# A change to a kernel

A Trainium2 kernel in raw Bass. Each change is traced through the code before it is run; then its result is given, and at the end why.

## The inputs

From the reference program:

~~~python
kernel_name = 'mk_xattn_ffn_d1_seqx_r8_51f745'
~~~

The reference program's inputs, by name, type and shape:

~~~text
x: float32 [8, 128, 512]
ctx_4096: float32 [8, 128, 512]
L0_xattn_Wq: float32 [512, 4096]
L0_xattn_bq: float32 [4096]
L0_xattn_Wkv: float32 [512, 2048]
L0_xattn_bkv: float32 [2048]
L0_xattn_Wo: float32 [4096, 512]
L0_xattn_bo: float32 [512]
L0_ffn_W_base: float32 [512, 512]
L0_ffn_b_base: float32 [512]
L0_ffn_lora_A: float32 [16, 8, 512]
L0_ffn_lora_B: float32 [16, 512, 8]
L0_ffn_router_W: float32 [16, 512]
L0_ffn_router_b: float32 [16]
L0_ffn_domain_prior: float32 [16]
L0_ffn_active: int32 [4]
~~~

## The kernel

This version passes the check below. Parts that the changes do not touch are left out, as marked.

~~~python
from contextlib import ExitStack
import concourse.bass as bass
from concourse import mybir
F32 = mybir.dt.float32
F32R = mybir.dt.float32r
I32 = mybir.dt.int32
ALU = mybir.AluOpType
ACT = mybir.ActivationFunctionType
AX_X = mybir.AxisListType.X
P = 128
B = 8
HID = 512
C = HID // P
G = 8
H = 4
UNITS = G * B
HALF = B // 2 * P
E_TOT, E_ACT, RANK = 16, 4, 8
ER, JR = E_TOT * RANK, E_ACT * RANK
STACK = 3 * JR
SCALE = float(P) ** -0.5
EPS = 1e-5
# ... lines 23 to 52 stand in the diff
    with stack:
        def sb(name, shape, dt=F32, within=stack):
            return within.enter_context(nc.sbuf_tensor(name, shape, dt))
        def ps(name, shape):
            return stack.enter_context(nc.psum_tensor(name, shape, F32))
        def sem(name):
            return stack.enter_context(nc.semaphore(name))
# ... lines 60 to 76 left out
        prior_eps = sb("prior_eps", [P, 1])
        exp_ahead = sb("exp_ahead", [P, 1])
# ... lines 79 to 89 left out
        log_prior = sb("log_prior", [P, E_ACT])
        gate_bias = sb("gate_bias", [P, E_ACT])
# ... lines 92 to 96 left out
        with ExitStack() as early:
            ctx_raw = sb("ctx_raw", [P, B, C, P], within=early)
        raw_q = sb("raw_q", [P, H, C, P])
        sum_q = sb("sum_q", [P, 2, 4, 2, P])
# ... lines 101 to 111 stand in the diff
            kst = sb("kst", [P, 2, HALF], within=first)
            norm_x = sb("norm_x", [P, 2, HID], within=first)
# ... lines 114 to 133 stand in the diff
        x2_lo = [xn_lo[:, 4 + i, 0, :].rearrange("p (c n) -> p c n", c=C) for i in range(2)]
        b_stack = wq_hi[0:STACK, 0:2, :, :].rearrange("p s c n -> p (s c n)")
# ... lines 136 to 141 left out
        k_kept = nc.dram_tensor("k_kept", (G, P, B * P), F32, kind="Internal").ap()
        vhi_kept = nc.dram_tensor("vhi_kept", (G, P, B, P), F32, kind="Internal").ap()
        vlo_kept = nc.dram_tensor("vlo_kept", (G, P, B, P), F32, kind="Internal").ap()
        score_ps = ps("score_ps", [P, H * P])
        pt_ps = ps("pt_ps", [P, H * P])
        att_ps = ps("att_ps", [P, H * P])
        out_ps = ps("out_ps", [P, HID])
        qx_ps = ps("qx_ps", [P, 2, HALF])
        qy_ps = ps("qy_ps", [P, 2, HALF])
        job_ps = [score_ps[:, :], pt_ps[:, :], att_ps[:, :], out_ps[:, :]]
        small_in, ffn_in, bo_in, base_in = (sem(n) for n in ("small_in", "ffn_in", "bo_in", "base_in"))
# ... lines 153 to 158 left out
        vhi_spilled = [sem(f"vhi_spilled{i}") for i in range(2)]
        vlo_spilled = [sem(f"vlo_spilled{i}") for i in range(2)]
        k_spilled = [sem(f"k_spilled{i}") for i in range(2)]
        k_in = [sem(f"k_in{i}") for i in range(2)]
        v_in = [sem(f"v_in{i}") for i in range(2)]
# ... lines 164 to 166 left out
        ctx_hi_done, ctx_lo_early, ctx_lo_late = sem("ctx_hi_done"), sem("ctx_lo_early"), sem("ctx_lo_late")
        wv_hi_done, wv_lo_first, wv_lo_second = sem("wv_hi_done"), sem("wv_lo_first"), sem("wv_lo_second")
        wk_hi_done, wk_lo_done = sem("wk_hi_done"), sem("wk_lo_done")
        v_done, k_done = sem("v_done"), sem("k_done")
        vhi_stored, vlo_stored, k_stored = sem("vhi_stored"), sem("vlo_stored"), sem("k_stored")
# ... lines 172 to 174 left out
        xhi_stored, xlo_stored = sem("xhi_stored"), sem("xlo_stored")
        prior_picked, prior_logged, gate_bias_done = (sem(n) for n in (
            "prior_picked", "prior_logged", "gate_bias_done"))
        bo_added = sem("bo_added")
        sum_step, wq_hi_done, wq_lo_done = sem("sum_step"), sem("wq_hi_done"), sem("wq_lo_done")
        q_done, qx_stored, qy_stored = sem("q_done"), sem("qx_stored"), sem("qy_stored")
        scored, maxed, exped, inverted, normed = (sem(n) for n in (
            "scored", "maxed", "exped", "inverted", "normed"))
        transposed, pthi_stored, ptlo_stored = sem("transposed"), sem("pthi_stored"), sem("ptlo_stored")
        attended, othi_stored, otlo_stored = sem("attended"), sem("othi_stored"), sem("otlo_stored")
        projected, y_added = sem("projected"), sem("y_added")
        wo_hi_done, wo_lo_done = sem("wo_hi_done"), sem("wo_lo_done")
        az_done, az_stored, bsel_done, bsel_hi, bsel_stored = (sem(n) for n in (
            "az_done", "az_stored", "bsel_done", "bsel_hi", "bsel_stored"))
        x2t_stored, x2hi_stored, x2lo_stored = sem("x2t_stored"), sem("x2hi_stored"), sem("x2lo_stored")
        lora_in_done, gate_step, gate_exped = sem("lora_in_done"), sem("gate_step"), sem("gate_exped")
# ... lines 191 to 198 stand in the diff
            return (turn if 0 <= turn < B else None), (mix if 0 <= mix < B else None)
        def unit(u):
            return 0 <= u < UNITS
        ALL_SLOTS = range(FIRST_SLOT, UNITS + 2)
        LAST = UNITS - B
        @block.sync
        def _(sp):
# ... lines 206 to 211 left out
            def load_wk(g):
                if g >= 2:
                    sp.wait_ge(wk_lo_done, g - 1)
                sp.dma_start(raw_k[:, g % 2, :, :], wk[g, :, :, :]).then_inc(rawk_in[g % 2], 16)
            def load_x(j):
                b = ROWS[j]
                sp.dma_start(y[:, b, :], x[:, b, :]).then_inc(x_in[j], 16)
            def spill_v(m):
# ... lines 220 to 226 left out
                sp.dma_start(vlo_kept[where, :, b, :].rearrange("g p n -> p g n"),
                             vst_lo[:, m % 2, :].bitcast(F32).rearrange("p (g n) -> p g n", g=H)
                             ).then_inc(vlo_spilled[m % 2], 16)
            def spill_k(m):
                g, half = divmod(m, 2)
                sp.wait_ge(k_stored, m + 1)
# ... lines 233 to 239 stand in the diff
                if g:
                    sp.wait_ge(wo_lo_done, H * (g - 1) + h + 1)
                sp.dma_start(raw_o[:, h, :], wo[H * g + h, :, :]).then_inc(rawo_in[h], 16)
            def load_kv(g):
                for i in range(2):
                    s = g // H
                    sp.wait_ge(k_spilled[i], 16 * (g + 1))
                    sp.wait_ge(vhi_spilled[i], 16 * H * (s + 1))
# ... lines 248 to 258 stand in the diff
            for b in range(1, B):
                load_ctx(b)
            load_wk(0)
# ... lines 262 to 265 left out
            sp.dma_start(bias_k[:, :], bk).then_inc(small_in, 16)
            sp.dma_start(bias_v[:, :], bv).then_inc(small_in, 16)
            load_wk(1)
# ... lines 269 to 305 stand in the diff
            for g in range(1, G):
                if g + 1 < G:
# ... lines 308 to 325 left out
        def _(pool):
# ... lines 327 to 334 left out
            def minus(dst, a, b):
                return nc.gpsimd.tensor_tensor(dst, a, b, ALU.subtract)
# ... lines 337 to 340 left out
            def low_k(g):
                pool.wait_ge(wk_hi_done, g + 1)
                minus(wk_lo[:, g % 2, :, :], raw_k[:, g % 2, :, :], wk_hi[:, g % 2, :, :].bitcast(F32)).then_inc(wk_lo_done, 1)
# ... lines 344 to 347 left out
            def power(first, count, seen):
                pool.wait_ge(eps_added, seen)
                nc.gpsimd.tensor_tensor(rstd[:, first:first + count], var_eps[:, first:first + count],
                                        minus_half[:, 0:count], ALU.pow).then_inc(rstd_done, 1)
            def add_bo(j):
                if j == 0:
                    pool.wait_ge(bo_in, 16)
                pool.wait_ge(rows_normed, j + 1)
                b = ROWS[j]
                nc.gpsimd.tensor_tensor(y[:, b, :], y[:, b, :], bo_all[:, :], ALU.add).then_inc(bo_added, 1)
            def x_low(i):
                cols = slice(i * P, (i + 1) * P)
                pool.wait_ge(xhi_stored, 3 * i + 1)
                minus(xn_lo[:, 0:2, :, cols], xt[:, 0, :, :].rearrange("p (k c) n -> p k c n", k=2),
                      xn_hi[:, 0:2, :, cols].bitcast(F32)).then_inc(xlo_stored, 1)
                pool.wait_ge(xhi_stored, 3 * i + 2)
                minus(xn_lo[:, 2, :, cols], xt[:, 1, 2:4, :], xn_hi[:, 2, :, cols].bitcast(F32)).then_inc(xlo_stored, 1)
                pool.wait_ge(xhi_stored, 3 * i + 3)
                minus(xn_lo[:, 3:7, :, cols], xt_sum[:, :, :, :], xn_hi[:, 3:7, :, cols].bitcast(F32)).then_inc(xlo_stored, 1)
            def sums(g, pair):
                i = PAIR[pair]
                one, two = raw_q[:, 2 * i, :, :], raw_q[:, 2 * i + 1, :, :]
                s = [sum_q[:, i, k, :, :] for k in range(4)]
                at = 8 * g + 4 * i
# ... lines 372 to 378 stand in the diff
                minus(s[1], s[0], one[:, 0:2, :]).then_inc(sum_step, 1)
                pool.wait_ge(sum_step, at + 3)
# ... lines 381 to 387 stand in the diff
                    src = raw_q[:, 2 * PAIR[pair] + h, c:c + 2, :]
                else:
                    src = sum_q[:, PAIR[pair], SUM_BLOCK[prod], :, :]
                minus(wq_lo[:, n % RING, :, :], src, wq_hi[:, n % RING, :, :].bitcast(F32)).then_inc(wq_lo_done, 1)
            def low_o(g, h):
                pool.wait_ge(wo_hi_done, H * g + h + 1)
                minus(wo_lo[:, h, :], raw_o[:, h, :], wo_hi[:, h, :].bitcast(F32)).then_inc(wo_lo_done, 1)
# ... lines 395 to 432 stand in the diff
                    n = NQ * g + i + RING
                    if n < NQ * G:
                        if n % NQ in (0, 3):
# ... lines 436 to 452 left out
        def _(act):
            def copy(dst, src):
                return nc.scalar.activation(dst, src, ACT.Copy)
# ... lines 456 to 464 left out
            def high_k(g):
                act.wait_ge(rawk_in[g % 2], 16 * (g // 2 + 1))
                if g >= 2:
                    act.wait_ge(k_done, 2 * (g - 1))
                copy(wk_hi[:, g % 2, :, :], raw_k[:, g % 2, :, :]).then_inc(wk_hi_done, 1)
            def store_v(m):
                act.wait_ge(v_done, m + 1)
# ... lines 472 to 483 stand in the diff
                if j >= 2:
                    act.wait_ge(xlo_stored, 3 * (j // 2))
                copy(xt[:, j % 2, :, :], qx_ps[:, j % 2, :].rearrange("p (c n) -> p c n", c=C)).then_inc(xt_stored, 1)
            def split_x(i):
                cols = slice(i * P, (i + 1) * P)
                act.wait_ge(xt_stored, 2 * i + 2)
                copy(xn_hi[:, 0:2, :, cols], xt[:, 0, :, :].rearrange("p (k c) n -> p k c n", k=2)).then_inc(xhi_stored, 1)
                copy(xn_hi[:, 2, :, cols], xt[:, 1, 2:4, :]).then_inc(xhi_stored, 1)
                act.wait_ge(xt_summed, 4 * i + 4)
# ... lines 493 to 499 stand in the diff
                    h, c = RAW_BLOCK[prod]
                    act.wait_ge(rawq_in[2 * PAIR[pair] + h], 16 * (g + 1))
                    src = raw_q[:, 2 * PAIR[pair] + h, c:c + 2, :]
                else:
                    act.wait_ge(sum_step, 8 * g + 4 * PAIR[pair] + 4)
                    src = sum_q[:, PAIR[pair], SUM_BLOCK[prod], :, :]
                copy(wq_hi[:, n % RING, :, :], src).then_inc(wq_hi_done, 1)
            def high_o(g, h):
                act.wait_ge(rawo_in[h], 16 * (g + 1))
                if g:
# ... lines 510 to 520 stand in the diff
            def exps(u):
                par = u % 2
                act.wait_ge(maxed, u + 1)
                for h in range(H):
                    last = nc.scalar.activation(prob[:, par, h, :], score_ps[:, h * P:(h + 1) * P], ACT.Exp,
                                                bias=neg_max[:, par, h:h + 1],
# ... lines 527 to 544 left out
            store_v(1)
# ... lines 546 to 595 stand in the diff
                src = qx_ps[:, 0, :].rearrange("p (c n) -> p c n", c=C)
                copy(x2_t, src).then_inc(x2t_stored, 1)
                copy(x2_hi[b % 2], src).then_inc(x2hi_stored, 1)
# ... lines 599 to 602 left out
            def store_zat(b):
                act.wait_ge(za_turned, b + 1)
                copy(za_stack[:, :], qx_ps[0:STACK, 1, 0:P]).then_inc(za_hi, 1)
            for u in ALL_SLOTS:
# ... lines 607 to 624 stand in the diff
                if u >= 0 and u % B == B - 1 and u < LAST:
                    for h in range(H):
                        high_o(u // B + 1, h)
                if turn is not None:
                    turn_x2(turn)
# ... lines 630 to 640 stand in the diff
        def _(dve):
            def selectors():
                dve.wait_ge(small_in, 6 * 16)
# ... lines 644 to 669 left out
            def minus(dst, a, b):
                return nc.vector.tensor_tensor(dst, a, b, ALU.subtract)
            def ctx_low(b):
                dve.wait_ge(ctx_hi_done, b + 1)
                cols = slice(b * P, (b + 1) * P)
                minus(ctx_lo[:, :, cols], ctx_raw[:, b, :, :], ctx_hi[:, :, cols].bitcast(F32)).then_inc(ctx_lo_early, 1)
            def low_v(i):
                dve.wait_ge(wv_hi_done, i + 1)
                cs = slice(2 * i, 2 * i + 2)
                minus(wv_lo[:, cs, :], raw_v[:, cs, :], wv_hi[:, cs, :].bitcast(F32)).then_inc(wv_lo_first, 1)
            def v_low(m):
# ... lines 681 to 687 stand in the diff
                for i in range(count):
                    dve.wait_ge(stats_done, seen + i + 1)
                    nc.vector.bn_aggr(mean_var[:, first + i, :], stats[:, first + i, :]).then_inc(aggr_done, 1)
# ... lines 691 to 697 left out
            def pair_stats(i):
                for j in (2 * i, 2 * i + 1):
                    dve.wait_ge(x_in[j], 16)
                    row_stats(j, ROWS[j])
                row_aggr(2 * i, 2, 2 * i)
            def first_norm(j):
                if j >= 2:
                    dve.wait_ge(rows_turned, j - 1)
                row_norm(norm_x[:, j % 2, :], j, ROWS[j], j // 2 + 1)
            def x_sums(i):
                one, two = xt[:, 0, :, :], xt[:, 1, :, :]
                t = [xt_sum[:, k, :, :] for k in range(4)]
                dve.wait_ge(xt_stored, 2 * i + 2)
                minus(t[0], two[:, 0:2, :], one[:, 0:2, :]).then_inc(xt_summed, 1)
                minus(t[2], two[:, 2:4, :], two[:, 0:2, :]).then_inc(xt_summed, 1)
                dve.wait_ge(xt_summed, 4 * i + 1)
                minus(t[1], two[:, 2:4, :], t[0]).then_inc(xt_summed, 1)
                dve.wait_ge(xt_summed, 4 * i + 3)
                minus(t[3], one[:, 2:4, :], t[1]).then_inc(xt_summed, 1)
# ... lines 717 to 731 left out
            def ot_low(t):
                dve.wait_ge(othi_stored, t + 1)
                nc.vector.scalar_tensor_tensor(ot_lo[:, t % 2, :], att_ps[:, :], bias_v[:, t // B:t // B + 1],
                                               ot_hi[:, t % 2, :].bitcast(F32), ALU.add,
                                               ALU.subtract).then_inc(otlo_stored, 1)
            def add_y(u):
                b = u % B
# ... lines 739 to 750 stand in the diff
                    dve.wait_ge(scored, B * (g - 1) + 4)
                nc.vector.scalar_tensor_tensor(dst, qy_ps[:, k, :], SCALE, other, ALU.mult,
                                               ALU.add).then_inc(qy_stored, 1)
            ctx_low(0)
            low_v(0)
# ... lines 756 to 788 stand in the diff
                minus(x2_lo[b % 2], x2_t, x2_hi[b % 2].bitcast(F32)).then_inc(x2lo_stored, 1)
# ... lines 790 to 814 left out
            for u in ALL_SLOTS:
                turn, mix = ffn_batches(u)
                late = u % B == 0
# ... lines 818 to 829 stand in the diff
                if turn is not None:
# ... lines 831 to 838 left out
                if mix is not None:
                    dve.wait_ge(ffn_done, mix + 1)
                    dve.wait_ge(base_added, mix + 1)
                    nc.vector.tensor_tensor(y[:, mix, :], qy_ps[:, mix % 2, :], y[:, mix, :],
# ... lines 843 to 849 stand in the diff
                if turn is not None:
                    gate_logits(turn)
                if LAST <= u < UNITS:
# ... lines 853 to 866 left out
        def _(pe):
            def three(dst, terms, start=True, stop=True, onto=False):
                n = len(terms)
                for i, (s_hi, s_lo, m_hi, m_lo) in enumerate(terms):
                    nc.tensor.matmul(dst, s_hi, m_hi, start=start and i == 0, stop=False, skip_group_check=onto)
                    nc.tensor.matmul(dst, s_hi, m_lo, start=False, stop=False, skip_group_check=onto)
                    ins = nc.tensor.matmul(dst, s_lo, m_hi, start=False, stop=stop and i == n - 1, skip_group_check=onto)
                return ins
# ... lines 875 to 886 stand in the diff
                    cols = slice(b * P, (b + 1) * P)
                    if s == 0:
                        pe.wait_ge(*((ctx_lo_early, b + 1) if b < 4 else (ctx_lo_late, b - 3)))
# ... lines 890 to 896 stand in the diff
            def turn_rows(src, dst):
                for c in range(C):
                    ins = nc.tensor.transpose(dst[:, c * P:(c + 1) * P], src[:, c * P:(c + 1) * P], ident[:, :])
                ins.then_inc(rows_turned, 1)
            def first_turn(j):
                pe.wait_ge(rows_normed, j + 1)
                if j >= 2:
# ... lines 904 to 910 stand in the diff
                    pe.wait_ge(qx_stored, x_count(g - 1, pair, 4))
                if prod in (6, 7, 4):
                    pe.wait_ge(qx_stored, x_count(g, pair, {6: 1, 7: 6, 4: 7}[prod]))
# ... lines 914 to 917 left out
                bank = qx_ps[:, k, :] if prod in SUM_X else qy_ps[:, k, :]
# ... lines 919 to 921 left out
            def scores(v):
                g, b = divmod(v, B)
                if b == 0:
                    pe.wait_ge(k_in[g % 2], 16 * (g // 2 + 1))
                    pe.wait_ge(qx_stored, x_count(g, "b", 4))
# ... lines 927 to 944 stand in the diff
            def attend(t):
                g, b = divmod(t, B)
# ... lines 947 to 962 stand in the diff
                    cols = slice(h * P, (h + 1) * P)
                    for i, (s, m) in enumerate(((ot_hi, wo_hi), (ot_hi, wo_lo), (ot_lo, wo_hi))):
                        ins = nc.tensor.matmul(out_ps[:, :], s[:, par, cols], m[:, h, :],
                                               start=(h == 0 and i == 0), stop=(h == H - 1 and i == 2))
                    ins.then_inc(projected, 1)
# ... lines 968 to 980 stand in the diff
                                               sel_e[:, :], start=True, stop=True)
                    ins.then_inc(prior_picked, 1)
# ... lines 983 to 999 stand in the diff
                    nc.tensor.matmul(qx_ps[:, 1, at:at + JR], la_raw[:, cols],
                                     sel_r[:, 0, :], start=True, stop=True)
# ... lines 1002 to 1008 stand in the diff
                pe.wait_ge(x2t_stored, b + 1)
                pe.wait_ge(az_stored, 1)
                for c in range(C):
                    ins = nc.tensor.matmul(qx_ps[:, 1, 0:JR + E_ACT], x2_t[:, c, :], az[:, c, :],
# ... lines 1013 to 1037 left out
            for u in ALL_SLOTS:
# ... lines 1039 to 1043 left out
                if mix is not None:
                    base_high(mix)
                    turn_za(mix)
# ... lines 1047 to 1052 stand in the diff
                    attend(u + 1)
# ... lines 1054 to 1057 left out
                if unit(u):
# ... lines 1059 to 1064 stand in the diff
    import numpy as np
# ... lines 1066 to 1102 left out
~~~

## The check

Each version is built for the chip and then run in the instruction-level simulator with its race detector on. The run must end, and the outputs must be finite and agree with the reference within bounds. A version can fail by a data race, a semaphore race, a deadlock, NaN or inf, wrong values, a read of memory that it has not written, or a refusal by the build. The simulator fills memory that was never written with NaN and refuses most reads of bytes that still belong to an earlier tile. The race detector takes semaphore waits and drains, with what follows from them, as order. Queue order serves between TensorE's matmuls and transposes, except in the row-tile case below; on another engine it does not order a compute instruction's write after an earlier compute instruction's read, whatever the distance. It also counts as data races, when nothing orders them, two engines on one PSUM bank and 32-partition quadrant, reads included; two matmuls from different row tiles of one tiling mode into one bank and quadrant; and two Pool instructions in which different Q7 cores both read or both write the same 16 partitions, the cores being counted from each operand's start partition. A wait on an engine's compute instruction covers its earlier compute instructions. Most reads of SBUF or PSUM bytes last written under another tensor's name are refused, padding included.

## Change 1, to the kernel above

~~~diff
--- before.py
+++ after.py
@@ -23,30 +23,46 @@
 PRIOR_EPS = 1e-12
 LORA_SCALING = 16.0 / 8.0
 WARM_UP = 12
-JOBS = ([("v", b) for b in range(B)] + [("k", n) for n in range(G)]
-        + [("v", B + b) for b in range(B)] + [("k", G + n) for n in range(G)])
+JOBS = ([("v", b) for b in range(B)] + [("k", n) for n in range(4)]
+        + [job for n in range(B) for job in (("v", B + n), ("k", 4 + n))] + [("k", n) for n in range(12, 16)])
 JOB_AT = {job: n for n, job in enumerate(JOBS)}
+EARLY_JOBS = 28
+JOB_BANK = [n % 4 for n in range(EARLY_JOBS)] + [2, 3, 2, 3]
+LATE_JOBS = {-2: (28, 29), -1: (30, 31)}
 ROWS = [0, 4, 1, 5, 2, 6, 3, 7]
-PRODUCTS = [("a", 1), ("a", 2), ("a", 6), ("b", 1), ("a", 7), ("b", 2), ("a", 4), ("b", 6),
-            ("a", 5), ("b", 7), ("b", 4), ("a", 3), ("b", 5), ("b", 3)]
-SLOTS = [0, 0, 1, 1, 2, 2, 3, 3, 4, 4, 5, 5, 6, 7]
-NQ = len(PRODUCTS)
+TURNS = {10: 0, 13: 1, 16: 2, 19: 3}
+FIRST_ORDER = [("a", 1), ("b", 1), ("a", 2), ("b", 2), ("a", 6), ("b", 6), ("a", 7), ("b", 7),
+               ("a", 4), ("b", 4), ("a", 5), ("b", 5), ("a", 3), ("b", 3)]
+FIRST_SLOTS = [-8, -8, -7, -7, -6, -6, -5, -5, -4, -4, -3, -3, -2, -1]
+NEXT_ORDER = [("a", 1), ("a", 2), ("a", 6), ("b", 1), ("a", 7), ("b", 2), ("a", 4), ("b", 6),
+              ("a", 5), ("b", 7), ("b", 4), ("a", 3), ("b", 5), ("b", 3)]
+NEXT_SLOTS = [0, 0, 1, 1, 2, 2, 3, 3, 4, 4, 5, 5, 6, 7]
+LAST_ORDER = [("a", 1), ("a", 2), ("b", 1), ("b", 2), ("a", 6), ("b", 6), ("a", 7), ("b", 7),
+              ("a", 4), ("b", 4), ("a", 5), ("b", 5), ("a", 3), ("b", 3)]
+LAST_SLOTS = [0, 0, 1, 1, 2, 2, 3, 3, 4, 5, 6, 7, 8, 9]
+NQ = len(FIRST_ORDER)
+ORDER = [FIRST_ORDER] + [NEXT_ORDER] * (G - 2) + [LAST_ORDER]
+IN_SLOT = {}
+for _g in range(G):
+    for _i in range(NQ):
+        _u = FIRST_SLOTS[_i] if _g == 0 else B * (_g - 1) + (LAST_SLOTS if _g == G - 1 else NEXT_SLOTS)[_i]
+        IN_SLOT.setdefault(_u, []).append((_g, _i))
 RING = 7
 PAIR = {"a": 0, "b": 1}
 SUM_X = (1, 6, 7, 4)
-X_ORDER = [k for k in PRODUCTS if k[1] in SUM_X]
-Y_ORDER = [k for k in PRODUCTS if k[1] not in SUM_X]
+X_GROUP, Y_GROUP = 8, 6
 X_BLOCK = {1: 0, 2: 1, 3: 2, 5: 3, 6: 4, 7: 5, 4: 6}
 RAW_BLOCK = {1: (0, 0), 2: (0, 2), 4: (1, 2)}
 SUM_BLOCK = {5: 0, 6: 1, 7: 2, 3: 3}
 FIRST_SLOT = -B
 def x_count(g, pair, prod):
-    return len(X_ORDER) * g + X_ORDER.index((pair, prod)) + 1
+    return X_GROUP * g + [k for k in ORDER[g] if k[1] in SUM_X].index((pair, prod)) + 1
 def y_count(g, pair, prod):
-    return len(Y_ORDER) * g + Y_ORDER.index((pair, prod)) + 1
+    return Y_GROUP * g + [k for k in ORDER[g] if k[1] not in SUM_X].index((pair, prod)) + 1
 def slot_products(u):
-    g = u // B + 1
-    return [(g, i) for i in range(NQ) if SLOTS[i] == u % B] if g < G else []
+    return IN_SLOT.get(u, [])
+def stored_late(g, i):
+    return g > 0 and ORDER[g][i] == ("a", 2)
 def build(nc, x, ctx_t, wq, wk, wv, wo, bq, bk, bv, bo, w_base, b_base, lora_a, lora_b,
           router_w, router_b, prior, active, out):
     stack = ExitStack()
@@ -101,11 +117,6 @@
         with ExitStack() as first:
             ctx_hi = sb("ctx_hi", [P, C, B * P], F32R, first)
             ctx_lo = sb("ctx_lo", [P, C, B * P], F32R, first)
-            wv_hi = sb("wv_hi", [P, C, HID], F32R, first)
-            wv_lo = sb("wv_lo", [P, C, HID], F32R, first)
-            raw_v = sb("raw_v", [P, C, HID], within=first)
-            vst_hi = sb("vst_hi", [P, 2, HID], F32R, first)
-            vst_lo = sb("vst_lo", [P, 2, HID], F32R, first)
             wk_hi = sb("wk_hi", [P, 2, C, P], F32R, first)
             wk_lo = sb("wk_lo", [P, 2, C, P], F32R, first)
             raw_k = sb("raw_k", [P, 2, C, P], within=first)
@@ -114,20 +125,32 @@
             xt = sb("xt", [P, 2, C, P], within=first)
             xt_sum = sb("xt_sum", [P, 4, 2, P], within=first)
             bo_all = sb("bo_all", [P, HID], within=first)
-        q_one = sb("q_one", [P, H, HALF])
-        q_two = sb("q_two", [P, 2, H, HALF])
-        q_first = sb("q_first", [P, 2, HALF])
-        pt_hi = sb("pt_hi", [P, H * P], F32R)
-        pt_lo = sb("pt_lo", [P, H * P], F32R)
+            raw_v = sb("raw_v", [P, C, HID], within=first)
+            wv_hi = sb("wv_hi", [P, C, HID], F32R, first)
+            wv_lo = sb("wv_lo", [P, C, HID], F32R, first)
+            vst_hi = sb("vst_hi", [P, 2, HID], F32R, first)
+            vst_lo = sb("vst_lo", [P, 2, HID], F32R, first)
         wo_hi = sb("wo_hi", [P, H, HID], F32R)
         wo_lo = sb("wo_lo", [P, H, HID], F32R)
         raw_o = sb("raw_o", [P, H, HID])
-        v_hi = sb("v_hi", [P, 2, B, P], F32R)
-        v_lo = sb("v_lo", [P, 2, B, P], F32R)
-        k_t = sb("k_t", [P, 2, B * P])
+        q_two_odd = sb("q_two_odd", [P, H, HALF])
+        k_odd = sb("k_odd", [P, B * P])
+        v_hi_odd = sb("v_hi_odd", [P, B, P], F32R)
+        v_lo_odd = sb("v_lo_odd", [P, B, P], F32R)
+        sb("place_of_kst", [P, 2, HALF])
+        q_one = sb("q_one", [P, H, HALF])
+        q_first = sb("q_first", [P, 2, HALF])
         prob = sb("prob", [P, 2, H, P])
+        pt_hi = sb("pt_hi", [P, H * P], F32R)
+        pt_lo = sb("pt_lo", [P, H * P], F32R)
         ot_hi = sb("ot_hi", [P, 2, H * P], F32R)
         ot_lo = sb("ot_lo", [P, 2, H * P], F32R)
+        k_even = sb("k_even", [P, B * P])
+        v_hi_even = sb("v_hi_even", [P, B, P], F32R)
+        v_lo_even = sb("v_lo_even", [P, B, P], F32R)
+        q_two_even = sb("q_two_even", [P, H, HALF])
+        q_two, k_t = [q_two_even, q_two_odd], [k_even, k_odd]
+        v_hi, v_lo = [v_hi_even, v_hi_odd], [v_lo_even, v_lo_odd]
         wb_hi = xn_hi[:, 0:2, :, :].rearrange("p k c n -> p (k c) n")
         wb_lo = xn_lo[:, 0:2, :, :].rearrange("p k c n -> p (k c) n")
         x2_hi = [xn_hi[:, 4 + i, 0, :].rearrange("p (c n) -> p c n", c=C) for i in range(2)]
@@ -191,8 +214,8 @@
         za_turned, za_hi, zat_stored = sem("za_turned"), sem("za_hi"), sem("zat_stored")
         base_added, ffn_done, out_added = sem("base_added"), sem("ffn_done"), sem("out_added")
         block = stack.enter_context(nc.Block())
-        def job_freed(n):
-            kind, m = JOBS[n]
+        def job_freed(bank, before=len(JOBS)):
+            kind, m = JOBS[max(n for n in range(before) if JOB_BANK[n] == bank)]
             return (vlo_stored if kind == "v" else k_stored), m + 1
         def ffn_batches(u):
             turn, mix = u - (UNITS - B + 1), u - (UNITS - B + 2)
@@ -233,7 +256,7 @@
                 sp.dma_start(k_kept[g, :, half * HALF:(half + 1) * HALF], kst[:, half, :]).then_inc(k_spilled[half], 16)
             def load_q(g, h):
                 if g:
-                    sp.wait_ge(wq_lo_done, NQ * (g - 1) + 1 + PRODUCTS.index(("a" if h < 2 else "b", 4)))
+                    sp.wait_ge(wq_lo_done, NQ * (g - 1) + 1 + ORDER[g - 1].index(("a" if h < 2 else "b", 4)))
                     sp.wait_ge(sum_step, 8 * (g - 1) + (4 if h < 2 else 8))
                 sp.dma_start(raw_q[:, h, :, :], wq[H * g + h, :, :, :]).then_inc(rawq_in[h], 16)
             def load_o(g, h):
@@ -248,11 +271,11 @@
                     sp.wait_ge(vlo_spilled[i], 16 * H * (s + 1))
                 if g >= 2:
                     sp.wait_ge(scored, B * (g - 1))
-                sp.dma_start(k_t[:, g % 2, :], k_kept[g, :, :]).then_inc(k_in[g % 2], 16)
+                sp.dma_start(k_t[g % 2][:, :], k_kept[g, :, :]).then_inc(k_in[g % 2], 16)
                 if g >= 2:
                     sp.wait_ge(attended, B * (g - 1))
-                sp.dma_start(v_hi[:, g % 2, :, :].bitcast(F32), vhi_kept[g, :, :, :]).then_inc(v_in[g % 2], 16)
-                sp.dma_start(v_lo[:, g % 2, :, :].bitcast(F32), vlo_kept[g, :, :, :]).then_inc(v_in[g % 2], 16)
+                sp.dma_start(v_hi[g % 2][:, :, :].bitcast(F32), vhi_kept[g, :, :, :]).then_inc(v_in[g % 2], 16)
+                sp.dma_start(v_lo[g % 2][:, :, :].bitcast(F32), vlo_kept[g, :, :, :]).then_inc(v_in[g % 2], 16)
             load_ctx(0)
             load_v(0, 0)
             load_v(0, 1)
@@ -269,37 +292,45 @@
             for j in range(4):
                 load_x(j)
             spill_v(0)
+            load_x(4)
+            load_x(5)
             spill_v(1)
-            for j in range(4, B):
-                load_x(j)
-            sp.dma_start(bo_all[:, :], bo.to_broadcast([P, HID])).then_inc(bo_in, 16)
-            for m in range(2, B):
-                spill_v(m)
+            load_x(6)
+            load_x(7)
+            spill_v(2)
             sp.wait_ge(wv_lo_first, 2)
             load_v(1, 0)
             load_v(1, 1)
-            for m in range(G):
-                if m % 2 == 0:
-                    load_wk(m // 2 + 2)
+            spill_v(3)
+            sp.dma_start(bo_all[:, :], bo.to_broadcast([P, HID])).then_inc(bo_in, 16)
+            for m in range(4, B):
+                spill_v(m)
+            load_wk(2)
+            load_wk(3)
+            sp.wait_ge(ctx_lo_late, 4)
+            for n in range(B, EARLY_JOBS):
+                kind, m = JOBS[n]
+                if kind == "v":
+                    spill_v(m)
+                else:
+                    spill_k(m)
+                    if m in (2, 4, 6, 8):
+                        load_wk(m // 2 + 3)
+                if 12 <= n < 12 + H:
+                    load_q(0, n - 12)
+            sp.wait_ge(v_done, 2 * B)
+            for i in range(2):
+                sp.wait_ge(vhi_spilled[i], 16 * B)
+                sp.wait_ge(vlo_spilled[i], 16 * B)
+            load_kv(0)
+            for h in range(H):
+                load_q(1, h)
+            for m in range(12, 15):
                 spill_k(m)
-            sp.wait_ge(ctx_lo_late, 4)
-            for h in range(H):
-                load_q(0, h)
-            for m in range(B, 2 * B):
-                spill_v(m)
-            sp.wait_ge(v_done, 2 * B)
+            sp.wait_ge(k_done, 2 * G)
             for h in range(H):
                 load_o(0, h)
-            for m in range(G, 2 * G):
-                if m % 2 == 0 and m // 2 + 2 < G:
-                    load_wk(m // 2 + 2)
-                spill_k(m)
-            sp.wait_ge(k_done, 2 * G)
-            load_kv(0)
-            load_q(1, 0)
-            load_q(1, 1)
-            load_q(1, 2)
-            load_q(1, 3)
+            spill_k(15)
             load_kv(1)
             for h in range(H):
                 load_o(1, h)
@@ -372,7 +403,7 @@
                 for h in range(2):
                     pool.wait_ge(rawq_in[2 * i + h], 16 * (g + 1))
                 if g:
-                    pool.wait_ge(wq_lo_done, NQ * (g - 1) + PRODUCTS.index((pair, 3)) + 1)
+                    pool.wait_ge(wq_lo_done, NQ * (g - 1) + ORDER[g - 1].index((pair, 3)) + 1)
                 nc.gpsimd.tensor_tensor(s[0], two[:, 0:2, :], two[:, 2:4, :], ALU.add).then_inc(sum_step, 1)
                 minus(s[2], one[:, 0:2, :], two[:, 0:2, :]).then_inc(sum_step, 1)
                 pool.wait_ge(sum_step, at + 1)
@@ -381,7 +412,7 @@
                 minus(s[3], one[:, 2:4, :], s[1]).then_inc(sum_step, 1)
             def low_q(n):
                 g, i = divmod(n, NQ)
-                pair, prod = PRODUCTS[i]
+                pair, prod = ORDER[g][i]
                 pool.wait_ge(wq_hi_done, n + 1)
                 if prod in RAW_BLOCK:
                     h, c = RAW_BLOCK[prod]
@@ -395,38 +426,34 @@
             for b in range(4, B):
                 ctx_low(b)
             low_k(0)
+            low_k(1)
             power(0, 2, 1)
-            low_k(1)
             power(2, 2, 2)
-            x_low(0)
             low_v(0)
             low_v(1)
             power(4, 2, 3)
-            x_low(1)
+            power(6, 2, 4)
             low_k(2)
-            power(6, 2, 4)
-            x_low(2)
             low_k(3)
-            x_low(3)
-            for j in range(B):
-                add_bo(j)
-            low_k(4)
-            low_k(5)
+            for i in range(4):
+                x_low(i)
+                add_bo(2 * i)
+                add_bo(2 * i + 1)
+                if i in (1, 2):
+                    low_k(3 + i)
             sums(0, "a")
             sums(0, "b")
             low_k(6)
-            low_q(0)
-            low_q(1)
+            for n in range(RING):
+                low_q(n)
             low_k(7)
-            for n in range(2, RING):
-                low_q(n)
             def add_base(b):
                 if b == 0:
                     pool.wait_ge(base_in, 16)
                 pool.wait_ge(rows_normed, B + b + 1)
                 nc.gpsimd.tensor_tensor(y[:, b, :], y[:, b, :], base_all, ALU.add).then_inc(base_added, 1)
             for u in ALL_SLOTS:
-                if u == FIRST_SLOT + 2:
+                if u == 0:
                     for h in range(H):
                         low_o(0, h)
                 for g, i in slot_products(u):
@@ -472,12 +499,12 @@
                 if m >= 2:
                     act.wait_ge(vhi_spilled[m % 2], 16 * (m // 2))
                     act.wait_ge(vlo_stored, m - 1)
-                copy(vst_hi[:, m % 2, :], job_ps[JOB_AT[("v", m)] % 4]).then_inc(vhi_stored, 1)
+                copy(vst_hi[:, m % 2, :], job_ps[JOB_BANK[JOB_AT[("v", m)]]]).then_inc(vhi_stored, 1)
             def store_k(m):
                 act.wait_ge(k_done, m + 1)
                 if m >= 2:
                     act.wait_ge(k_spilled[m % 2], 16 * (m // 2))
-                nc.scalar.activation(kst[:, m % 2, :], job_ps[JOB_AT[("k", m)] % 4], ACT.Identity,
+                nc.scalar.activation(kst[:, m % 2, :], job_ps[JOB_BANK[JOB_AT[("k", m)]]], ACT.Identity,
                                      bias=bias_k[:, m // 2:m // 2 + 1]).then_inc(k_stored, 1)
             def store_xt(j):
                 act.wait_ge(rows_turned, j + 1)
@@ -493,7 +520,7 @@
                 copy(xn_hi[:, 3:7, :, cols], xt_sum[:, :, :, :]).then_inc(xhi_stored, 1)
             def high_q(n):
                 g, i = divmod(n, NQ)
-                pair, prod = PRODUCTS[i]
+                pair, prod = ORDER[g][i]
                 if n >= RING:
                     act.wait_ge(q_done, n - RING + 1)
                 if prod in RAW_BLOCK:
@@ -510,11 +537,16 @@
                     act.wait_ge(projected, H * (B * g - 1) + h + 1)
                 copy(wo_hi[:, h, :], raw_o[:, h, :]).then_inc(wo_hi_done, 1)
             def store_qx(g, i):
-                pair, prod = PRODUCTS[i]
+                pair, prod = ORDER[g][i]
                 k = PAIR[pair]
                 one, two = 2 * k, 2 * k + 1
-                dst, h = {1: (q_first[:, k, :], one), 6: (q_two[:, g % 2, one, :], one),
-                          7: (q_two[:, g % 2, two, :], two), 4: (q_one[:, two, :], two)}[prod]
+                dst, h = {1: (q_first[:, k, :], one), 6: (q_two[g % 2][:, one, :], one),
+                          7: (q_two[g % 2][:, two, :], two), 4: (q_one[:, two, :], two)}[prod]
+                if (g, pair, prod) == (0, "a", 6):
+                    act.wait_ge(vlo_stored, 2 * B)
+                    for j in range(2):
+                        act.wait_ge(vhi_spilled[j], 16 * B)
+                        act.wait_ge(vlo_spilled[j], 16 * B)
                 act.wait_ge(q_done, NQ * g + i + 1)
                 nc.scalar.activation(dst, qx_ps[:, k, :], ACT.Identity, bias=bias_q[:, H * g + h:H * g + h + 1],
                                      scale=SCALE).then_inc(qx_stored, 1)
@@ -546,50 +578,35 @@
             split_ctx(6)
             split_ctx(7)
             store_v(2)
+            store_v(3)
             high_k(0)
-            store_v(3)
+            store_v(4)
             high_k(1)
-            for m in range(4, B):
+            for m in range(5, B):
                 store_v(m)
-            store_xt(0)
-            store_xt(1)
-            act.wait_ge(small_in, 6 * 16)
             high_v(1, 0)
             high_v(1, 1)
-            store_k(0)
-            split_x(0)
-            store_k(1)
-            store_xt(2)
-            store_xt(3)
-            high_k(2)
-            store_k(2)
-            split_x(1)
-            store_k(3)
-            store_xt(4)
-            store_xt(5)
-            high_k(3)
-            store_k(4)
-            split_x(2)
-            store_k(5)
-            store_xt(6)
-            store_xt(7)
-            high_k(4)
-            store_k(6)
-            split_x(3)
-            store_k(7)
-            high_k(5)
-            act.wait_ge(prior_picked, 1)
-            nc.scalar.activation(log_prior[:, :], qy_ps[:, 0, 0:E_ACT], ACT.Ln,
-                                 bias=prior_eps[:, 0:1]).then_inc(prior_logged, 1)
-            nc.scalar.activation(exp_ahead[:, :], prior_eps[:, :], ACT.Exp)
-            for m in range(B, 2 * B):
-                store_v(m)
-            for m in range(G, 2 * G):
-                if m % 2 == 0 and m // 2 + 2 < G:
-                    high_k(m // 2 + 2)
-                store_k(m)
-                if m < 2 * G - 1:
-                    high_q(m - G)
+            act.wait_ge(small_in, 6 * 16)
+            for n in range(B, EARLY_JOBS):
+                kind, m = JOBS[n]
+                if kind == "v":
+                    store_v(m)
+                else:
+                    store_k(m)
+                    if m % 2 and m // 2 + 2 < G:
+                        high_k(m // 2 + 2)
+                if n in TURNS:
+                    store_xt(2 * TURNS[n])
+                    store_xt(2 * TURNS[n] + 1)
+                if n - 1 in TURNS:
+                    split_x(TURNS[n - 1])
+                if n >= EARLY_JOBS - RING:
+                    high_q(n - EARLY_JOBS + RING)
+                if n == 22:
+                    act.wait_ge(prior_picked, 1)
+                    nc.scalar.activation(log_prior[:, :], qy_ps[:, 0, 0:E_ACT], ACT.Ln,
+                                         bias=prior_eps[:, 0:1]).then_inc(prior_logged, 1)
+                    nc.scalar.activation(exp_ahead[:, :], prior_eps[:, :], ACT.Exp)
             act.wait_ge(bias_done, 1)
             def turn_x2(b):
                 act.wait_ge(rows_turned, B + b + 1)
@@ -607,18 +624,20 @@
                 turn, mix = ffn_batches(u)
                 if unit(u + 1):
                     store_pt(u + 1)
+                if u == 0:
+                    for h in range(H):
+                        high_o(0, h)
                 if unit(u + 2):
                     exps(u + 2)
                 if mix is not None:
                     store_zat(mix)
+                for n in LATE_JOBS.get(u, ()):
+                    store_k(JOBS[n][1])
                 for g, i in slot_products(u):
-                    if PRODUCTS[i][1] in SUM_X:
+                    if ORDER[g][i][1] in SUM_X:
                         store_qx(g, i)
                 if unit(u + 1):
                     store_ot(u + 1)
-                if u == FIRST_SLOT + 2:
-                    for h in range(H):
-                        high_o(0, h)
                 for g, i in slot_products(u):
                     if NQ * g + i + RING < NQ * G:
                         high_q(NQ * g + i + RING)
@@ -630,11 +649,12 @@
                 if u == LAST:
                     act.wait_ge(az_done, 1)
                     copy(az[:, :, :], qx_ps[:, 1, 0:C * (JR + E_ACT)].rearrange("p (c n) -> p c n", c=C)).then_inc(az_stored, 1)
-                    act.wait_ge(bsel_done, 1)
-                    copy(b_stack, qy_ps[0:STACK, 1, :]).then_inc(bsel_hi, 1)
                     for c in range(C):
                         act.wait_ge(rawo_in[c], 16 * (G + 1))
                         copy(wb_hi[:, c, :], raw_o[:, c, :]).then_inc(wo_hi_done, 1)
+                if u == LAST + 1:
+                    act.wait_ge(bsel_done, 1)
+                    copy(b_stack, qy_ps[0:STACK, 1, :]).then_inc(bsel_hi, 1)
                 if turn is not None:
                     gate_exp(turn)
         @block.vector
@@ -681,7 +701,7 @@
                 dve.wait_ge(vhi_stored, m + 1)
                 if m >= 2:
                     dve.wait_ge(vlo_spilled[m % 2], 16 * (m // 2))
-                minus(vst_lo[:, m % 2, :], job_ps[JOB_AT[("v", m)] % 4], vst_hi[:, m % 2, :].bitcast(F32)).then_inc(vlo_stored, 1)
+                minus(vst_lo[:, m % 2, :], job_ps[JOB_BANK[JOB_AT[("v", m)]]], vst_hi[:, m % 2, :].bitcast(F32)).then_inc(vlo_stored, 1)
             def row_stats(j, b):
                 nc.vector.bn_stats(stats[:, j, :], y[:, b, :]).then_inc(stats_done, 1)
             def row_aggr(first, count, seen):
@@ -739,12 +759,12 @@
                 dve.wait_ge(projected, H * u + H)
                 nc.vector.tensor_tensor(y[:, b, :], out_ps[:, :], y[:, b, :], ALU.add).then_inc(y_added, 1)
             def store_qy(g, i):
-                pair, prod = PRODUCTS[i]
+                pair, prod = ORDER[g][i]
                 k = PAIR[pair]
                 one, two = 2 * k, 2 * k + 1
                 dst, other, read = {2: (q_one[:, one, :], q_first[:, k, :], 1),
-                                    5: (q_two[:, g % 2, two, :], q_two[:, g % 2, two, :], 7),
-                                    3: (q_two[:, g % 2, one, :], q_two[:, g % 2, one, :], 6)}[prod]
+                                    5: (q_two[g % 2][:, two, :], q_two[g % 2][:, two, :], 7),
+                                    3: (q_two[g % 2][:, one, :], q_two[g % 2][:, one, :], 6)}[prod]
                 dve.wait_ge(q_done, NQ * g + i + 1)
                 dve.wait_ge(qx_stored, x_count(g, pair, read))
                 if prod == 2 and g:
@@ -756,33 +776,36 @@
             low_v(1)
             for b in range(1, 4):
                 ctx_low(b)
-            v_low(0)
-            v_low(1)
+            for m in range(3):
+                v_low(m)
             selectors()
-            v_low(2)
+            v_low(3)
+            v_low(4)
             pair_stats(0)
-            v_low(3)
+            v_low(5)
+            pair_stats(1)
             first_norm(0)
             first_norm(1)
-            v_low(4)
-            pair_stats(1)
-            v_low(5)
+            v_low(6)
             pair_stats(2)
-            v_low(6)
+            v_low(7)
             pair_stats(3)
-            v_low(7)
-            for i in range(4):
-                if i < 3:
-                    first_norm(2 * i + 2)
-                    first_norm(2 * i + 3)
-                if i:
-                    dve.wait_ge(xlo_stored, 3 * i)
-                x_sums(i)
-            dve.wait_ge(prior_logged, 1)
-            nc.vector.tensor_tensor(gate_bias[:, :], qy_ps[:, 0, E_ACT:2 * E_ACT], log_prior[:, :],
-                                    ALU.add).then_inc(gate_bias_done, 1)
-            for m in range(B, 2 * B):
-                v_low(m)
+            for n in range(B, EARLY_JOBS):
+                kind, m = JOBS[n]
+                if kind == "v":
+                    v_low(m)
+                if n in TURNS:
+                    i = TURNS[n]
+                    if i < 3:
+                        first_norm(2 * i + 2)
+                        first_norm(2 * i + 3)
+                    if i:
+                        dve.wait_ge(xlo_stored, 3 * i)
+                    x_sums(i)
+                if n == 23:
+                    dve.wait_ge(prior_logged, 1)
+                    nc.vector.tensor_tensor(gate_bias[:, :], qy_ps[:, 0, E_ACT:2 * E_ACT], log_prior[:, :],
+                                            ALU.add).then_inc(gate_bias_done, 1)
             dve.wait_ge(bo_added, B)
             def x2_low(b):
                 dve.wait_ge(x2hi_stored, b + 1)
@@ -818,12 +841,12 @@
                 if unit(u + 2):
                     maxes(u + 2)
                 for g, i in slot_products(u - 1):
-                    if PRODUCTS[i] == ("a", 2):
+                    if stored_late(g, i):
                         store_qy(g, i)
                 if unit(u + 1):
                     pt_low(u + 1)
                 for g, i in slot_products(u):
-                    if PRODUCTS[i][1] not in SUM_X and PRODUCTS[i] != ("a", 2):
+                    if ORDER[g][i][1] not in SUM_X and not stored_late(g, i):
                         store_qy(g, i)
                 if mix is not None:
                     za_low(mix)
@@ -843,7 +866,7 @@
                                             ALU.add).then_inc(out_added, 1)
                 if turn is not None and u < UNITS:
                     x2_low(turn)
-                if u == LAST:
+                if u == LAST + 1:
                     b_low()
                 if unit(u):
                     add_y(u)
@@ -875,12 +898,12 @@
             def job(n):
                 kind, m = JOBS[n]
                 if n >= 4:
-                    pe.wait_ge(*job_freed(n - 4))
+                    pe.wait_ge(*job_freed(JOB_BANK[n], n))
                 if kind == "k":
                     g, half = divmod(m, 2)
                     cols = slice(half * HALF, (half + 1) * HALF)
                     pe.wait_ge(wk_lo_done, g + 1)
-                    three(job_ps[n % 4], [(wk_hi[:, g % 2, c, :], wk_lo[:, g % 2, c, :], ctx_hi[:, c, cols],
+                    three(job_ps[JOB_BANK[n]], [(wk_hi[:, g % 2, c, :], wk_lo[:, g % 2, c, :], ctx_hi[:, c, cols],
                                            ctx_lo[:, c, cols]) for c in range(C)]).then_inc(k_done, 1)
                 else:
                     s, b = divmod(m, B)
@@ -890,7 +913,7 @@
                     for i in range(2):
                         if b == 0:
                             pe.wait_ge(wv_lo_second if s else wv_lo_first, i + 1)
-                        ins = three(job_ps[n % 4], [(ctx_hi[:, c, cols], ctx_lo[:, c, cols], wv_hi[:, c, :],
+                        ins = three(job_ps[JOB_BANK[n]], [(ctx_hi[:, c, cols], ctx_lo[:, c, cols], wv_hi[:, c, :],
                                                      wv_lo[:, c, :]) for c in (2 * i, 2 * i + 1)],
                                     start=i == 0, stop=i == 1)
                     ins.then_inc(v_done, 1)
@@ -904,7 +927,7 @@
                     pe.wait_ge(xt_stored, j - 1)
                 turn_rows(norm_x[:, j % 2, :], qx_ps[:, j % 2, :])
             def product(g, i):
-                pair, prod = PRODUCTS[i]
+                pair, prod = ORDER[g][i]
                 k, n = PAIR[pair], NQ * g + i
                 pe.wait_ge(wq_lo_done, n + 1)
                 if prod == 1 and g:
@@ -927,18 +950,16 @@
                     pe.wait_ge(qy_stored, y_count(g, "b", 2))
                 if b == 4:
                     pe.wait_ge(qy_stored, y_count(g, "b", 3))
-                if v:
-                    pe.wait_ge(exped, v)
+                pe.wait_ge(exped, v) if v else pe.wait_ge(*job_freed(0))
                 cols = slice((b % 4) * P, (b % 4 + 1) * P)
                 for h in range(H):
-                    q = q_one[:, h, cols] if b < 4 else q_two[:, g % 2, h, cols]
-                    ins = nc.tensor.matmul(score_ps[:, h * P:(h + 1) * P], q, k_t[:, g % 2, b * P:(b + 1) * P],
+                    q = q_one[:, h, cols] if b < 4 else q_two[g % 2][:, h, cols]
+                    ins = nc.tensor.matmul(score_ps[:, h * P:(h + 1) * P], q, k_t[g % 2][:, b * P:(b + 1) * P],
                                            start=True, stop=True)
                 ins.then_inc(scored, 1)
             def turn_probs(t):
                 pe.wait_ge(normed, t + 1)
-                if t:
-                    pe.wait_ge(ptlo_stored, t)
+                pe.wait_ge(ptlo_stored, t) if t else pe.wait_ge(*job_freed(1))
                 for h in range(H):
                     ins = nc.tensor.transpose(pt_ps[:, h * P:(h + 1) * P], prob[:, t % 2, h, :], ident[:, :])
                 ins.then_inc(transposed, 1)
@@ -947,16 +968,14 @@
                 if b == 0:
                     pe.wait_ge(v_in[g % 2], 32 * (g // 2 + 1))
                 pe.wait_ge(ptlo_stored, t + 1)
-                if t:
-                    pe.wait_ge(otlo_stored, t)
-                three(att_ps[:, :], [(v_hi[:, g % 2, b, :], v_lo[:, g % 2, b, :], pt_hi[:, :], pt_lo[:, :])]
+                pe.wait_ge(otlo_stored, t) if t else pe.wait_ge(*job_freed(2))
+                three(att_ps[:, :], [(v_hi[g % 2][:, b, :], v_lo[g % 2][:, b, :], pt_hi[:, :], pt_lo[:, :])]
                       ).then_inc(attended, 1)
             def project(u):
                 g, b = divmod(u, B)
                 par = u % 2
                 pe.wait_ge(otlo_stored, u + 1)
-                if u:
-                    pe.wait_ge(y_added, u)
+                pe.wait_ge(y_added, u) if u else pe.wait_ge(*job_freed(3))
                 for h in range(H):
                     if b == 0:
                         pe.wait_ge(wo_lo_done, H * g + h + 1)
@@ -968,13 +987,12 @@
             pe.wait_ge(ident_done, 1)
             for _ in range(WARM_UP):
                 nc.tensor.matmul(qx_ps[:, 0, 0:P], ident[:, :], ident[:, :], start=True, stop=True)
-            for n in range(len(JOBS)):
+            for n in range(EARLY_JOBS):
                 job(n)
-                if JOBS[n] in (("v", B - 1), ("k", 1), ("k", 3), ("k", 5)):
-                    i = {("v", B - 1): 0, ("k", 1): 1, ("k", 3): 2, ("k", 5): 3}[JOBS[n]]
-                    first_turn(2 * i)
-                    first_turn(2 * i + 1)
-                if JOBS[n] == ("k", 7):
+                if n in TURNS:
+                    first_turn(2 * TURNS[n])
+                    first_turn(2 * TURNS[n] + 1)
+                if n == 21:
                     pe.wait_ge(sel_step, 9)
                     for i in range(2):
                         ins = nc.tensor.matmul(qy_ps[:, 0, i * E_ACT:(i + 1) * E_ACT], prior_rows[:, i, :],
@@ -983,17 +1001,16 @@
             pe.wait_ge(xlo_stored, 12)
             pe.wait_ge(xt_stored, B)
             pe.wait_ge(gate_bias_done, 1)
-            pe.wait_ge(bo_added, B)
             def turn_x2(b):
                 pe.wait_ge(rows_normed, B + b + 1)
                 if b:
                     pe.wait_ge(x2lo_stored, b)
                 else:
-                    pe.wait_ge(qx_stored, len(X_ORDER) * G)
+                    pe.wait_ge(qx_stored, X_GROUP * G)
                 turn_rows(norm_y[:, b % 2, :], qx_ps[:, 0, :])
             def lora_weights():
                 pe.wait_ge(ffn_in, 3 * 16)
-                pe.wait_ge(qx_stored, len(X_ORDER) * G)
+                pe.wait_ge(qx_stored, X_GROUP * G)
                 for c in range(C):
                     at = c * (JR + E_ACT)
                     cols = slice(c * P, (c + 1) * P)
@@ -1002,7 +1019,8 @@
                     ins = nc.tensor.matmul(qx_ps[:, 1, at + JR:at + JR + E_ACT], rw_raw[:, cols], sel_e[:, :],
                                            start=True, stop=True)
                 ins.then_inc(az_done, 1)
-                pe.wait_ge(qy_stored, len(Y_ORDER) * G)
+            def lora_select():
+                pe.wait_ge(qy_stored, Y_GROUP * G)
                 nc.tensor.matmul(qy_ps[0:STACK, 1, :], sel_r[:, :, :].rearrange("p s n -> p (s n)"), lb_raw,
                                  start=True, stop=True).then_inc(bsel_done, 1)
             def lora_in(b):
@@ -1047,6 +1065,8 @@
                     if turn is not None and u >= UNITS:
                         turn_x2(turn)
                     base_low(mix)
+                for n in LATE_JOBS.get(u, ()):
+                    job(n)
                 for g, i in slot_products(u):
                     product(g, i)
                 if unit(u + 1):
@@ -1059,6 +1079,8 @@
                     project(u)
                 if u == LAST:
                     lora_weights()
+                if u == LAST + 1:
+                    lora_select()
                 if turn is not None:
                     lora_in(turn)
 def kernel(**inputs):
~~~

### Trace

1. Hunks in order.
 - Constants: `JOBS` reordered, `EARLY_JOBS`=28, `JOB_BANK`, `LATE_JOBS`, `TURNS`, and three product orders with slots.
 - SBUF: `first` is reordered; the later tensors are reordered and split into even/odd, with `place_of_kst` added.
 - `job_freed` now takes a bank.
 - SP: new order of loads and spills.
 - Pool: new order; `low_o(0)` moves to u=0.
 - ACT: new store order; waits before q_two_even; late `store_k`; `bsel` moves to LAST+1.
 - DVE: new order; `stored_late`; `b_low` moves to LAST+1.
 - PE: bank waits for unit 0, late jobs, `lora_select`; the `bo_added` wait goes.

2. Jobs. n=0-7 are v0-7, 8-11 are k0-3, 12-27 alternate v8,k4,...,v15,k11, and 28-31 are k12-15. `JOB_BANK` ends 2,3,2,3. `job_freed(JOB_BANK[n], n)` gives: n=4, job 0; n=28, job 26 (v15, vlo_stored 16); n=29, job 27 (k_stored 12); n=30, job 28 (k_stored 13); n=31, k_stored 14. For unit 0: bank 0 ends with n=24 (v14, vlo_stored 15), bank 1 with n=25 (k10), bank 2 with n=30 (k14, 15), bank 3 with n=31 (16). Each wait names the last evacuation of its bank, and vlo_stored follows ACT's vhi read.

3. Overlay, KiB from the start of `first`. Old: ctx_hi 0-16, ctx_lo 16-32, wk_hi 32-36, wk_lo 36-40, raw_k 40-44, kst 44-48, norm_x 48-52, xt 52-56, xt_sum 56-60, bo_all 60-62, raw_v 62-70, wv_hi 70-78, wv_lo 78-86, vst_hi 86-90, vst_lo 90-94. New: wo_hi 0, wo_lo 8, raw_o 16, q_two_odd 24, k_odd 32, v_hi_odd 36, v_lo_odd 40, place 44, q_one 48, q_first 56, prob 60, pt_hi 64, pt_lo 66, ot_hi 68, ot_lo 72, k_even 76, v_hi_even 80, v_lo_even 84, q_two_even 88-96. The high mark grows from 94 to 96 KiB; the whole sum cannot be formed from the printed lines.

4. Do late jobs 28-31 lose ctx or wk? `load_o(0)` writes raw_o after `sp.wait_ge(k_done, 2 * G)`, and `load_kv(1)` writes 32-44 after the same wait. wo_hi and wo_lo follow rawo_in. q_two_odd is first written at slot 1 by ACT, which waited for k_done 16 in store_k(15). kst stays untouched under `place_of_kst`, so spill_k(15) is not disturbed. Closed.

5. Is q_first or q_one written over live norm_x, xt or xt_sum? PE waits `xlo_stored, 12` and `xt_stored, B` before the products; Pool's last x_low follows split_x(3), which waited for xt_summed 16. q_done carries that to ACT and DVE. Closed.

6. prob covers bo_all, and PE's `bo_added` wait is gone. exps waits maxed; DVE passes `dve.wait_ge(bo_added, B)` before its slot loop, so before any maxes. raw_v and wv under prob, pt and ot: ACT and DVE pass v_done 16 directly or through vhi_stored 16. Closed.

7. q_two_even over vst_hi/vst_lo: first write is store_qx(0,"a",6) at slot -6, behind vlo_stored 16 and both spilled semaphores at 128 (eight spills per parity). k_even and v_even DMAs wait v_done 16 and the same 128s, and the vlo spill must itself follow vlo_stored. The Trainium skill says a DMA is only known landed at its full count; 128 is the full count. Closed.

8. Can the early part lock?
 - SP: load_wk(4) at n=10 needs low_k(2), and high_k(2) runs on ACT at n=9. load_wk(5) at n=13 needs low_k(3), from high_k(3) at n=11. load_wk(6) at n=17 needs low_k(4): Pool gets there after x_low(1), whose split is ACT n=14, and high_k(4) at n=15. load_wk(7) at n=21 needs low_k(5): split_x(2) at n=17, high_k(5) at n=19.
 - ACT up to n=19 needs spills no later than SP n=15 (store_k(7) needs spill_k(5)).
 - PE: k8 at n=21 needs low_k(4), k10 at n=25 needs low_k(5).
 - DVE: first_norm(0) needs power(0), behind low_k(1), whose high_k(1) follows store_v(4). pair_stats(1) reads x_in 2,3, loaded before spill_v(0).
 - high_q(4) at n=25 needs sums(0,"a"), after x_low(3), from split_x(3) at n=20.
No cycle.

9. Late part. spill_k(12) follows load_q(1), which needs wq_lo_done 9 and 10, reached at slots -8 and -7. store_k(14) at u=-1 waits spill_k(12), and store_k(15) waits spill_k(13); both are before SP's k_done wait. high_o(0) at u=0 waits load_o(0), which needs job 31 at u=-1. attend(0) at u=-1 comes after job(30) in PE and waits k_stored 15; ACT's store_k(14) waits only k_done and a spill. Closed.

10. Product orders. Each pair keeps 1,2,6,7,4,5,3 in all three lists, so bank reuse waits hold. x_count(0,b,4)=8 with b4 in slot -4; scores(0) wants it about u=-2. Last group: b4 at u=53, scores(56) at u=54; b3 at u=57, scores(60) at u=58. store_qy(7,b,2) at u=49 waits scored 52, which is v=51, issued at u=49. With `stored_late`, a2 is stored at slot+1 ahead of b2, matching y_count.

11. Tail. Products a3, b3 now run at u=56, 57 while wb_hi is written at LAST. wb_hi is xn blocks 0 and 1; product 3 uses block 2 (`X_BLOCK` 3:2), and x2_hi uses 4 and 5. Blocks 0,1 are read by products 1 and 2, finished before az_done. qx is full by u=53, so lora_weights proceeds. lora_select waits qy_stored 48; DVE stores b3 early in slot 57, before x2_low and b_low. ACT's b_stack copy over ring slots 0,1 follows bsel_done, which follows every product on PE. Lines 136-141 hold other views that are not shown.

12. Ring: low_q(n) is issued at the slot of n-7, always earlier than product n (n=14 at slot -5, used at slot 0). load_q(g+1) waits for the index of product 4, the last raw reader, and for the sums. Closed.

13. The riskiest new access is DMA or ACT writing the tail of `first` while late jobs run; step 4's k_done wait and step 7's spill waits close it. What remains is unseen space (2 KiB more) and hidden tail views. The forecast is that the run ends with right values.

Verdict before the run: it passes the check (chance of passing: 77 in 100).

### Result

The version passed the check. It also gave the right result on a Trainium2 chip.

## Why change 1 passed

A near version failed with a data race:

~~~text
RaceCondition: Single-core race (core 0)
WRITE(q_two_even) without proper synchronization with prior op READ(vst_hi) which is DVE instruction #78, but this WRITE is only synchronized with DVE instructions through #76.
Prior Instruction I-2591 : DVE TensorTensor wait:S[vlo_spilled1]>=112 out=[dt.float32r@vst_lo_set+512:[[1024, 128], [1, 512]]] in=[dt.float32@att_ps_set:[[512, 128], [1, 512]], dt.float32@vst_hi_set+512:[[1024, 128], [1, 512]]] op=AluOpType.subtract  update:S[vlo_stored]++1
[cut]
~~~

From that version to this one:

~~~diff
--- before.py
+++ after.py
@@ -543,4 +543,9 @@
                 dst, h = {1: (q_first[:, k, :], one), 6: (q_two[g % 2][:, one, :], one),
                           7: (q_two[g % 2][:, two, :], two), 4: (q_one[:, two, :], two)}[prod]
+                if (g, pair, prod) == (0, "a", 6):
+                    act.wait_ge(vlo_stored, 2 * B)
+                    for j in range(2):
+                        act.wait_ge(vhi_spilled[j], 16 * B)
+                        act.wait_ge(vlo_spilled[j], 16 * B)
                 act.wait_ge(q_done, NQ * g + i + 1)
                 nc.scalar.activation(dst, qx_ps[:, k, :], ACT.Identity, bias=bias_q[:, H * g + h:H * g + h + 1],
~~~

The easiest place to break is the new overlay of `q_two_even` on `vst_hi` and `vst_lo`. DVE's `v_low` reads `vst_hi` and writes `vst_lo`, and the spill DMAs read both, while ACT's `store_qx(0, ("a", 6))` makes the first write of `q_two_even` in slot -6. Its ordinary wait, `q_done`, reaches DVE only through what PE has waited for. PE's early jobs end at n=27, and no job before that waits for v15's `vlo_stored`: the bank of v15 is 2 (n=26; n=24 holds v14 in bank 0), and bank 2's next job is n=28, which runs at slot -2.

The near version lacks the added block. Its message shows the ACT write covered only through DVE #76, while DVE #78 still reads `vst_hi+512`, the odd half, with `vlo_spilled1>=112`; 112 = 16·7 is the value that `v_low(15)` waits for, and no other `v_low` waits for it on `vlo_spilled1`, so the read is that of v15.

Here `act.wait_ge(vlo_stored, 2 * B)` orders that read, and the waits on `vhi_spilled[j]` and `vlo_spilled[j]` at `16 * B` = 128 order the eight spills of each parity. The rule that ordering between these engines must come from semaphore waits and drains, with what follows from them, is the check's; that a DMA has landed only at its full count is from the Trainium skill's DMA page.

The trace in hindsight. Step 7 decided it: `vlo_stored` 16 and both spill semaphores at 128 close the write over `vst_hi` and `vst_lo`, exactly what the near version lacked.

Step 9 holds in "load_q(1), which needs wq_lo_done 9 and 10, reached at slots -8 and -7": `low_q` 0 to 6 run before the slots, so count 9 comes with n=8 in slot -8, and 10 with n=9 in slot -7. No step of the trace is shown false by the printed code.

Step 11 rested partly on left-out views, and step 3 could not form the space total; the pass settles both for the build and simulator.

To carry over. When buffers are reordered so that a new tensor overlays staging still read by another engine and by DMAs, check that its first writer waits for the last such read and for every spill's full count, not only for its own producer.
